# A change to a kernel

A Trainium2 kernel in raw Bass. Each change is traced through the code before it is run; then its result is given, and at the end why.

## The inputs

From the reference program:

~~~python
kernel_name = 'mk_macaron_d1_jaxref_r4_3b79d4'
_drawn_inputs = setup_inputs
def setup_inputs(seed: int=0):
    np.random.seed(seed)
    _w = jnp.asarray
    def _L0_attn_setup():
        import jax, jax.numpy as jnp
        import numpy as np
        from jax import lax
        B, T, HID, NH = (4, 512, 256, 16)
        D = HID // NH
        LN_EPS = 1e-05
        NORM_EPS = 1e-06
        key = jax.random.key(seed)
        ks = jax.random.split(key, 3)
        s = 0.02
        return {'x': jax.random.normal(ks[0], (B, T, HID), jnp.float32), 'ln_g': jnp.ones((HID,), jnp.float32), 'ln_b': jnp.zeros((HID,), jnp.float32), 'w_qkvb': jax.random.normal(ks[1], (HID, 4 * HID), jnp.float32) * s, 'b_qkvb': jnp.zeros((4 * HID,), jnp.float32), 'w_out': jax.random.normal(ks[2], (HID, HID), jnp.float32) * s, 'b_out': jnp.zeros((HID,), jnp.float32)}
    _L0_attn_in = _L0_attn_setup()
    def _L0_ffn_setup():
        import jax, jax.numpy as jnp
        import numpy as np
        D_IN, D_HID = (256, 1024)
        def _ternary(key, shape):
            return jax.random.randint(key, shape, -1, 2).astype(jnp.float32)
        def _tlin(x, w, s):
            return jnp.einsum('bsi,oi->bso', x, w) * s
        key = jax.random.key(seed)
        ks = jax.random.split(key, 12)
        inv = lambda fan: 1.0 / np.sqrt(fan).astype(np.float32)
        return {'x': jax.random.normal(ks[0], (4, 512, D_IN), dtype=jnp.float32), 'w1_w': _ternary(ks[1], (D_HID, D_IN)), 'w1_s': jax.random.uniform(ks[2], (D_HID,), dtype=jnp.float32) * inv(D_IN), 'w2_w': _ternary(ks[3], (D_HID, D_IN)), 'w2_s': jax.random.uniform(ks[4], (D_HID,), dtype=jnp.float32) * inv(D_IN), 'h1_w': _ternary(ks[5], (D_HID, D_HID)), 'h1_s': jax.random.uniform(ks[6], (D_HID,), dtype=jnp.float32) * inv(D_HID), 'h2_w': _ternary(ks[7], (D_HID, D_HID)), 'h2_s': jax.random.uniform(ks[8], (D_HID,), dtype=jnp.float32) * inv(D_HID), 'w3_w': _ternary(ks[9], (D_IN, D_HID)), 'w3_s': jax.random.uniform(ks[10], (D_IN,), dtype=jnp.float32) * inv(D_HID)}
    _L0_ffn_in = _L0_ffn_setup()
    _d = {'L0_attn_x': _L0_attn_in['x'], 'L0_attn_ln_g': _L0_attn_in['ln_g'], 'L0_attn_ln_b': _L0_attn_in['ln_b'], 'L0_attn_w_qkvb': _L0_attn_in['w_qkvb'], 'L0_attn_b_qkvb': _L0_attn_in['b_qkvb'], 'L0_attn_w_out': _L0_attn_in['w_out'], 'L0_attn_b_out': _L0_attn_in['b_out'], 'L0_ffn_w1_w': _L0_ffn_in['w1_w'], 'L0_ffn_w1_s': _L0_ffn_in['w1_s'], 'L0_ffn_w2_w': _L0_ffn_in['w2_w'], 'L0_ffn_w2_s': _L0_ffn_in['w2_s'], 'L0_ffn_h1_w': _L0_ffn_in['h1_w'], 'L0_ffn_h1_s': _L0_ffn_in['h1_s'], 'L0_ffn_h2_w': _L0_ffn_in['h2_w'], 'L0_ffn_h2_s': _L0_ffn_in['h2_s'], 'L0_ffn_w3_w': _L0_ffn_in['w3_w'], 'L0_ffn_w3_s': _L0_ffn_in['w3_s']}
    _x0 = _d['L0_attn_x']
    _d['L0_attn_x'] = jax.random.normal(jax.random.fold_in(jax.random.key(seed), 1), (4, 1024, 256), dtype=_x0.dtype)
    del _x0
    return _d
def setup_inputs(seed=0):
    import zlib
    import numpy as np
    out = dict(_drawn_inputs(seed))
    spreads = {'L0_attn_ln_g': (1.0, 0.2),
     'L0_attn_ln_b': (0.0, 0.1),
     'L0_attn_b_qkvb': (0.0, 0.1),
     'L0_attn_b_out': (0.0, 0.1)}
    factors = {}
    for name, (base, spread) in spreads.items():
        noise = np.random.default_rng([zlib.crc32(name.encode()), seed]).standard_normal(out[name].shape)
        drawn = base * np.exp(spread * noise) if base else spread * noise
        out[name] = jnp.asarray(drawn.astype(out[name].dtype))
    for name, factor in factors.items():
        out[name] = (out[name] * factor).astype(out[name].dtype)
    return out
~~~

## The kernel

This version passes the check below. Parts that the changes do not touch are left out, as marked.

~~~python
from contextlib import ExitStack
import concourse.bass as bass
from concourse import mybir
F32 = mybir.dt.float32
F16 = mybir.dt.float16
ALU = mybir.AluOpType
ACT = mybir.ActivationFunctionType
AX = mybir.AxisListType
P = 128
B, T, HID = 4, 1024, 256
NH, D = 16, 16
FF = 1024
LN_EPS = 1e-5
NORM_EPS = 1e-6
KT_IN = HID // P
KT_FF = FF // P
SLAB_T = 128
SLABS = T // SLAB_T
N = B * SLAB_T
C = 16
CH = SLAB_T // C
HP = P // D
QUADS = P // 32
GB = KT_IN * B
GP = GB // 2
ITEMS = GP * CH
RUNS = 2 * ITEMS
COLS = KT_IN * N
HALVES = 2
HCH = CH // HALVES
HRUNS = RUNS // HALVES
RING = 4
PAR = {}
for _name, _n in (("w1_s", KT_FF), ("w2_s", KT_FF), ("h1_s", KT_FF), ("h2_s", KT_FF), ("w3_s", KT_IN),
                  ("ln_g", KT_IN), ("ln_b", KT_IN), ("b_qkvb", 4 * KT_IN), ("b_out", KT_IN)):
    PAR[_name] = (sum(n for _, n in PAR.values()), _n)
NPAR = sum(n for _, n in PAR.values())
W_AT = {}
for _name, _n in (("w1", KT_IN * FF), ("w2", KT_IN * FF), ("h1", KT_FF * FF), ("h2", KT_FF * FF), ("w3", KT_FF * HID)):
    W_AT[_name] = (sum(n for _, n in W_AT.values()), _n)
W_COLS = sum(n for _, n in W_AT.values())
# ... lines 42 to 44 left out
W_DONE = {name: -(-(at + n) // W_PIECE) for name, (at, n) in W_AT.items()}
KK = [(t, t) for t in range(1, C)]
QK = [(t, t + 1) for t in range(C)]
KK_AT = [HRUNS * t * (t - 1) // 2 for t in range(C + 1)]
DOTS = HALVES * (len(KK) + len(QK))
DOT_KK = [h * len(KK) for h in range(HALVES)]
DOT_QK = [HALVES * len(KK) + h * len(QK) for h in range(HALVES)]
SPLITS = DOT_QK[1] - DOT_KK[1]
PAIR_BUFFERS, HALF_BUFFERS = 4, 3
L2, L3, LO = 2 * KT_FF, 2 * KT_FF + 4 * KT_FF, 2 * KT_FF + 8 * KT_FF
SLOTS = LO + KT_FF
FFN_BANKS = 4
FFN_S, FFN_V = 4 * KT_FF, KT_IN
FFN_U = FFN_S + FFN_V
# ... lines 59 to 73 stand in the diff
E_PROJ = [2, 3, 4, 5, 8, 9, 10, 11]
E_NORM, E_KROOT = 7, 10
E_RETR = [14] + [29 + 16 * c for c in range(CH - 1)]
E_STATE = [E_RETR[0] + 13] + [e + 14 for e in E_RETR[1:]]
E_OUT = 160
LN_B = dict(sum=11, mean=12, square=15, sq_sum=16, var=19, root=25, apply=45, low=47)
LN_NEXT = dict(sum=50, mean=53, square=61, sq_sum=62, var=65, root=109, apply=125, low=127)
LN_ATT = dict(sum=129, mean=131, square=142, sq_sum=143, var=146, root=164, apply=168, y_root=172, low=174)
LN_ATT_FIRST = dict(sum=-18, mean=-15, square=-13, sq_sum=-11, var=-9, root=-4, apply=-2, y_root=4, low=8)
LN_LAST = dict(sum=0, mean=2, square=4, sq_sum=5, var=6, root=8, apply=13, low=13)
LN_SECOND = dict(sum=46, mean=48, square=50, sq_sum=51, var=54, root=60, apply=70, y_root=75, low=80)
QUARTERS = 4
SOLVE_B = {8: "offset", 9: 0, 10: 1, 11: 2, 12: 3}
BESIDE_B = {(1, "d"): "norm"}
# ... lines 88 to 90 left out
BOTH, ONE_FIRST, ONE_LAST = (TICKS, 0, 1, 1), (SLOTS, -18, 20, 18), (SLOTS, 0, 1, 17)
def ticks_of(slot, kind):
    slots, start, head_slots, head_ticks = kind
    def upto(x):
        if x <= head_slots:
            return start + x * head_ticks // head_slots
        rest = TICKS - start - head_ticks
        return start + head_ticks + (x - head_slots) * rest // (slots - head_slots)
    return range(upto(slot), upto(slot + 1))
def is_zero(v):
    return isinstance(v, int) and v == 0
def reads(who, j):
    return ATT_USES[:j + 1].count(who)
def dots_beside(c):
    if 1 <= c < HCH:
        return range(DOT_KK[1] + 5 * (c - 1), DOT_KK[1] + 5 * c)
    if c >= HCH:
        return range(DOT_QK[0] + 4 * (c - HCH), DOT_QK[0] + 4 * (c - HCH) + 4)
    return range(0)
TAKE_STEPS = range(6, C, 2)
PAIR_LEAD = {False: 4, True: 6}
HIGH_LEAD, LOW_LEAD = 4, 3
DOT_TICK = {DOT_KK[0] + i: E_RETR[0] + 2 + 2 * i // 3 for i in range(len(KK))}
# ... lines 114 to 119 stand in the diff
    return [q for q, e in DOT_TICK.items() if e == tick and split in (None, is_split(q))]
def dot(q):
    if q < DOT_QK[0]:
        h, j = divmod(q, len(KK))
        return (False, h) + KK[j]
    h, j = divmod(q - DOT_QK[0], len(QK))
    return (True, h) + QK[j]
def build(nc, x, w, wqkvb, wout, par, out):
    with ExitStack() as ctx:
        def sb(name, shape, dt=F32):
            return ctx.enter_context(nc.sbuf_tensor(name, shape, dt))
        def bank(name):
            return ctx.enter_context(nc.psum_tensor(name, [P, 512], F32))
        def sem(name):
            return ctx.enter_context(nc.semaphore(name))
# ... lines 135 to 145 left out
        quad_ones = sb("quad_ones", [P, QUADS])
        side_ones = sb("side_ones", [P, 2])
        X = sb("X", [P, RING, KT_IN, N])
# ... lines 149 to 157 left out
        hid_lo = [sb(f"hid_lo{i}", [P, KT_FF, N], F16) for i in range(2)]
        KQ = sb("KQ", [P, 2, COLS])
        V = sb("V", [P, COLS])
        beta = sb("beta", [P, COLS])
        U = sb("U", [P, COLS])
        O = sb("O", [P, COLS])
        k_sq = O
        O_in = sb("O_in", [P, COLS])
        k_raw = O_in
        NK = sb("NK", [P, HALVES, KK_AT[C]])
        stage = NK[:, :, :].rearrange("p h n -> p (h n)")
        pairs = sb("pairs", [P, PAIR_BUFFERS, N])
        pairs_hi = sb("pairs_hi", [P, HALF_BUFFERS, N], F16)
        pairs_lo = sb("pairs_lo", [P, HALF_BUFFERS, N], F16)
# ... lines 172 to 193 stand in the diff
        ffn_filled, ffn_read, ffn_added = sem("ffn_filled"), sem("ffn_read"), sem("ffn_added")
        hid_mixed, hid_hi_ready, hid_lo_ready = sem("hid_mixed"), sem("hid_hi_ready"), sem("hid_lo_ready")
        att_filled, att_read_v, att_read_s = sem("att_filled"), sem("att_read_v"), sem("att_read_s")
        att_offset, att_normed, k_rooted, y_inverted, y_rooted = (sem(n) for n in (
# ... lines 198 to 205 stand in the diff
            return par_sb[:, a:a + 1]
        def weight(name, k, m):
            at, n = W_AT[name]
            width = HID if name == "w3" else FF
            a = at + k * width + m * P
            return w_sb[:, a:a + P]
        def slab(s):
            return X[:, bass.ds(s % RING, 1), :, :].rearrange("p s k n -> p (s k) n")
        def both(ap):
            return ap.unsqueeze(1).to_broadcast([P, KT_IN, N])
        def half(ap, h):
            return ap.rearrange("p (g h r t) -> p g h r t", h=HALVES, r=2 * HCH, t=C)[:, :, h, :, :]
        def at_chunk(ap, c):
            return ap.rearrange("p (g c b t) -> p g c b t", c=CH, b=2, t=C)[:, :, c, :, :]
        def packed(ap, n):
            return ap.rearrange("p (g r w) -> p g r w", g=GP, w=n)
        def nk_row(t, c):
            row = NK[:, c // HCH, KK_AT[t]:KK_AT[t + 1]]
# ... lines 224 to 229 stand in the diff
            w = dot(q)[3]
            return buf[:, q % buf.shape[1], 0:HRUNS * w]
        block = ctx.enter_context(nc.Block())
        FIRST, SECOND = (0, 0, 0), (1, 2, 1)
        LAST2, LAST = (2 * SLABS - 2, 0, SLABS - 2), (2 * SLABS - 1, 2, SLABS - 1)
        def calls_of(s):
            return (s * 2, 0, s + 1), (s * 2 + 1, 2, s - 1)
        def run(eng, alone, iteration, norm_only):
            second = (1, 1, "ffn1", 1, 0)
            alone(FIRST, (0, 0, "ffn1", 0, 0), second)
            iteration(0, ONE_FIRST, SECOND, None, ((2, 0, "att", None, 0), None, (3, 2, "ffn1", 2, 1), None))
            norm_only((4, 1, "att", None, 1))
            with eng.Fori(1, SLABS - 2) as s:
                a, b = calls_of(s)
# ... lines 244 to 250 left out
        def squares(job):
            ys = job[4]
            return gate if isinstance(ys, int) and ys == SLABS else xn
        def in_order(s, kind, a, b, jobs, attention, ln, ffn, lag=0):
            calls = [c for c in (a, b) if c]
            for slot in range(kind[0]):
                for tick in ticks_of(slot, kind):
                    for job, at in zip(jobs, (LN_ATT_FIRST, LN_B if a else LN_LAST, LN_NEXT, LN_ATT)):
                        if job:
                            for part in [p for p, e in at.items() if e == tick]:
# ... lines 261 to 268 left out
        def by_itself(call, job, second, ln, ffn, lag=0):
            whole_norm(job, ln)
            for k in range(SLOTS):
                if second:
                    for part in [p for p, e in LN_SECOND.items() if e == k]:
# ... lines 274 to 277 left out
        def _(sp):
            def load(s, slot):
                sp.dma_start(X[:, bass.ds(slot, 1), :, :], x[:, bass.ds(s, 1), :, :]).then_inc(x_loaded, 16)
            def store(s, slot):
                sp.dma_start(out[:, bass.ds(s, 1), :, :], X[:, bass.ds(slot, 1), :, :]).then_inc(stored, 16)
            def stage_piece(i):
                if i >= W_STAGES:
                    sp.wait_ge(w_ready, i - W_STAGES + 1)
# ... lines 286 to 304 left out
                sp.wait_ge(x_loaded, s * 16 + 16 * RING)
                load(s + RING, s % RING)
            for s in range(SLABS - RING, SLABS):
                sp.wait_ge(ffn_added, ((2 * s + 3 if s < SLABS - 2 else SLABS + s) + 1) * FFN_V)
                store(s, s % RING)
            sp.wait_ge(stored, 16 * SLABS)
        @block.gpsimd
        def _(pool):
            pool.memset(average[:, :], 1.0 / HID).then_inc(masks_ready, 1)
            pool.memset(head_ones[:, :], 1.0).then_inc(masks_step, 1)
            pool.wait_ge(masks_step, 1)
            view = head_ones[:, :].rearrange("p (h i) -> p h i", i=D)
            pool.affine_select(out=view, in_=view, compare_op=ALU.is_ge, fill=0.0, base=0,
                               pattern=[[-D, HP], [0, D]], channel_multiplier=1).then_inc(masks_step, 1)
# ... lines 319 to 325 stand in the diff
                i, s, kind, n, _ = job
                if part == "sum":
                    if kind == "ffn1":
                        pool.wait_ge(x_loaded, s * 16 + 16)
                    elif kind == "ffn2":
                        pool.wait_ge(att_read_v, (s + 1) * AV)
                    else:
                        pool.wait_ge(ffn_added, (s + 1) * FFN_V if isinstance(s, int) and s < 2 else (s * 2 - 1) * FFN_V)
                    if not is_zero(i):
                        pool.wait_ge(ln_normed, i * 1)
                    pool.tensor_tensor(feature_sum.unsqueeze(1), slab(s)[:, 0:1, :], slab(s)[:, 1:2, :], ALU.add).then_inc(ln_summed, 1)
                if part == "sq_sum":
                    pool.wait_ge(ln_squared, i * 1 + 1)
                    sq = squares(job)
                    pool.tensor_tensor(feature_sum, sq[:, 0, :], sq[:, 1, :], ALU.add).then_inc(ln_sq_summed, 1)
                if part == "low" and kind != "att":
                    pool.wait_ge(ln_hi, n * 1 + 1)
                    pool.tensor_tensor(xn_lo[:, :, :], xn[:, :, :], xn_hi[:, :, :], ALU.subtract).then_inc(ln_lo, 1)
                if part == "low" and kind == "att":
                    pool.wait_ge(y_rooted, s * 1 + 1)
                    pool.tensor_tensor(xc[:, :, :], xc[:, :, :], both(roots[:, 0, :]), ALU.mult).then_inc(y_scaled, 1)
                    pool.wait_ge(y_scaled, s * 1 + 1)
                    resid = slab(s + RING)
                    pool.tensor_tensor(resid, resid, xc[:, :, :], ALU.add).then_inc(y_added, 1)
            def low(n, u):
                layer, m = divmod(u, KT_FF)
                pool.wait_ge(hid_hi_ready, n * UNITS + (u + 1))
                pool.tensor_tensor(hid_lo[layer % 2][:, m, :], hid[:, u % 3, :], hid_hi[layer % 2][:, m, :],
                                   ALU.subtract).then_inc(hid_lo_ready, 1)
            def ffn(call, k):
                n, _, _ = call
                if k < L2 and k % 2:
                    m = k // 2
                    pool.wait_ge(ffn_read, n * FFN_S + (2 * m + 2))
                    pool.tensor_tensor(hid[:, m % 3, :], hid[:, m % 3, :], gate[:, m % 2, :], ALU.mult).then_inc(hid_mixed, 1)
                    if m >= 1:
                        low(n, m - 1)
                elif k == L2:
                    low(n, KT_FF - 1)
                elif L2 <= k < LO and k % 8 == 7:
                    u = KT_FF + (k - L2) // 8 * 2
                    low(n, u)
                    low(n, u + 1)
            def make_pairs(s, q):
                of_q, h, t, w = dot(q)
                if q == 0:
                    pool.wait_ge(k_ready, s * KT_IN + KT_IN)
                if q >= PAIR_BUFFERS:
# ... lines 374 to 386 stand in the diff
                    pool.wait_ge(dstate_ready, s * CH + c)
                pool.wait_ge(k_turned, s * CH + (c + 1))
                keys = KTr[:, c % 2, :, :].unsqueeze(2)
                pool.tensor_tensor(Kz[:, :, :].rearrange("p g (q w) -> p g q w", w=32),
                                   keys.to_broadcast([P, GP, QUADS, 32]),
                                   quad_ones[:, :].unsqueeze(1).unsqueeze(3).to_broadcast([P, GP, QUADS, 32]),
                                   ALU.mult).then_inc(kz_ready, 1)
            def attention(s, e):
                for q in dots_at(e + LOW_LEAD, True):
                    low_pairs(s, q)
                for split, lead in PAIR_LEAD.items():
                    for q in dots_at(e + lead, split):
                        make_pairs(s, q)
                for c in range(CH):
                    if e == E_RETR[c] + 6:
# ... lines 402 to 408 left out
        def _(act):
            act.wait_ge(par_loaded, 16)
            act.mul(w3_half[:, :], par_sb[:, PAR["w3_s"][0]:PAR["w3_s"][0] + KT_IN], 0.5).then_inc(consts_ready, 1)
            act.mul(ln_gain[:, :], par_sb[:, PAR["ln_g"][0]:PAR["ln_g"][0] + KT_IN],
                    (1.0 + LN_EPS) ** -0.5).then_inc(consts_ready, 1)
            act.wait_ge(consts_ready, 2)
            def ln(part, job):
# ... lines 416 to 427 left out
                if part == "apply":
# ... lines 429 to 433 left out
                    else:
                        act.copy(xn_hi[:, :, :], xn[:, :, :]).then_inc(ln_hi, 1)
            def high(n, u):
# ... lines 437 to 439 left out
                act.copy(hid_hi[layer % 2][:, m, :], hid[:, u % 3, :]).then_inc(hid_hi_ready, 1)
# ... lines 441 to 466 left out
                    for i in range(2):
                        act.wait_ge(ffn_read, n * FFN_S + (KT_FF + u + i + 1))
                        high(n, u + i)
            def project(s, i):
                j, use = PROJ[i], U_PROJ[i]
                which, g = divmod(j, KT_IN)
                cols = slice(g * N, (g + 1) * N)
                ps = att_bank[use % ATT_BANKS][:, :]
                dest = (KQ[:, 1, cols], k_raw[:, cols], V[:, cols], beta[:, cols])[which]
                act.wait_ge(att_filled, s * ATT_U + (use + 1))
                if which == 1:
                    act.activation(k_sq[:, cols], ps, ACT.Square, bias=p("b_qkvb", j))
                act.activation(dest, ps, ACT.Sigmoid if which == 3 else ACT.Identity, bias=p("b_qkvb", j)).then_inc(att_read_s, 1)
# ... lines 480 to 486 stand in the diff
                    high_pairs(s, q)
                for i in range(len(PROJ)):
                    if e == E_PROJ[i] + 1:
                        project(s, i)
                if e == E_KROOT:
# ... lines 492 to 500 stand in the diff
                in_order(s, kind, a, b, jobs, attention, ln, ffn, ACT_LAG)
            run(act, alone, iteration, lambda job: whole_norm(job, ln))
        @block.vector
        def _(dve):
            dve.wait_ge(masks_ready, 2)
            of_head = head_ones[:, :].rearrange("p (q b w) -> p q b w", b=2, w=D)[:, :, :, 0]
            nc.vector.tensor_reduce(quad_ones[:, :], of_head, AX.X, ALU.add).then_inc(side_ready, 1)
            nc.vector.tensor_reduce(side_ones[:, :], of_head.rearrange("p q b -> p b q"), AX.X, ALU.add).then_inc(side_ready, 1)
            nc.vector.tensor_scalar(head_minus[:, :], head_ones[:, :], -1.0, None, ALU.mult).then_inc(side_ready, 1)
# ... lines 510 to 517 stand in the diff
                nc.vector.tensor_copy(w_sb[:, i * W_PIECE:(i + 1) * W_PIECE], stage[:, a:a + W_PIECE]).then_inc(w_ready, 1)
            def ln_center(job):
                i, s, _, _, ys = job
                if not is_zero(ys):
                    dve.wait_ge(y_added, ys * 1)
                dve.wait_ge(ln_filled, i * 2 + 1)
                nc.vector.tensor_tensor(xc[:, :, :], slab(s), both(ln_bank[:, :]), ALU.subtract).then_inc(ln_read, 1)
            def ln_offset(job):
                i, s, kind, _, _ = job
                dve.wait_ge(ln_filled, i * 2 + 2)
                if kind == "att":
                    nc.vector.tensor_scalar(roots[:, 1, :], ln_bank[:, :], LN_EPS * LN_EPS / (1 + LN_EPS), None, ALU.add).then_inc(att_offset, 1)
                nc.vector.tensor_scalar(roots[:, 0, :], ln_bank[:, :], LN_EPS, None, ALU.add).then_inc(ln_read, 1)
            def ln_recip(job, quarter=None):
# ... lines 532 to 538 left out
                if quarter is not None:
                    r = r[:, quarter * N // QUARTERS:(quarter + 1) * N // QUARTERS]
                done = nc.vector.reciprocal(r, r)
                if quarter in (None, QUARTERS - 1):
                    done.then_inc(ln_inverted, 1)
            def ln_invert(job):
                ln_offset(job)
                ln_recip(job)
            def ln_part(job, part):
                if isinstance(part, str):
                    dict(center=ln_center, offset=ln_offset, invert=ln_invert, norm=ln_norm)[part](job)
                else:
                    ln_recip(job, part)
            def ln_norm(job):
# ... lines 553 to 559 stand in the diff
                    dve.wait_ge(ln_read, i * 2 + 2)
                    nc.vector.reciprocal(roots[:, 0, :], roots[:, 0, :]).then_inc(y_inverted, 1)
            def ffn_out(call):
                n, off, s = call
                xs = slab(s)
                for m in range(KT_IN):
                    j = FFN_S + m
                    dve.wait_ge(ffn_filled, n * FFN_U + (j + 1))
                    nc.vector.scalar_tensor_tensor(xs[:, m, :], ffn_ps(off, j), w3_half[:, m:m + 1],
                                                   xs[:, m, :], ALU.mult, ALU.add).then_inc(ffn_added, 1)
            def use(s, j):
                dve.wait_ge(att_filled, s * ATT_U + (j + 1))
                return att_bank[j % ATT_BANKS]
            def key_invert(s):
                for g in range(KT_IN):
                    ps = use(s, U_NORM + g)
                    nc.vector.tensor_scalar(k_sq[:, g * N:(g + 1) * N], ps[:, :], NORM_EPS * NORM_EPS, None, ALU.max).then_inc(att_read_v, 1)
                dve.wait_ge(att_read_v, s * AV + reads("V", U_NORM + 1))
                nc.vector.reciprocal(k_sq[:, :], k_sq[:, :]).then_inc(att_step, 1)
            def key_scale(s):
                dve.wait_ge(k_rooted, s * 1 + 1)
                for g in range(KT_IN):
                    cols = slice(g * N, (g + 1) * N)
                    nc.vector.tensor_tensor(KQ[:, 0, cols], k_raw[:, cols], k_sq[:, cols], ALU.mult).then_inc(k_ready, 1)
# ... lines 584 to 590 stand in the diff
                                            ALU.mult).then_inc(att_read_v, 1)
# ... lines 592 to 598 stand in the diff
            def chunk(s, c, beside, call, job):
                count = [STEP_KNORM + c * CHUNK_STEPS]
                def step(ins):
                    count[0] += 1
                    ins.then_inc(att_step, 1)
# ... lines 604 to 634 stand in the diff
                        ffn_out(call)
# ... lines 636 to 662 stand in the diff
                xs = slab(s)
                for m in range(KT_IN):
                    ps = use(s, U_OUT + m)
                    nc.vector.scalar_tensor_tensor(xs[:, m, :], ps[:, :], p("b_out", m), xs[:, m, :],
                                                   ALU.add, ALU.add).then_inc(att_read_v, 1)
                if att_job:
                    ln_norm(att_job)
            def alone(call, job, second):
                ln_center(job)
                ln_invert(job)
                ln_norm(job)
                if second:
                    for i in range(W_PIECES):
                        convert(i)
# ... lines 677 to 684 left out
            def iteration(s, kind, a, b, jobs):
# ... lines 686 to 697 left out
                dve.wait_ge(att_read_s, s * AS + 6)
                for c in range(CH):
# ... lines 700 to 708 left out
        def _(pe):
# ... lines 710 to 729 left out
            def ffn(call, k, starting=False):
                n, off, _ = call
                def loaded(name):
                    if starting:
                        pe.wait_ge(w_ready, W_DONE[name])
                if k < L2:
# ... lines 736 to 741 left out
                    for kk in range(KT_IN):
                        for part, v in enumerate((xn_hi, xn_lo)):
                            mm = nc.tensor.matmul(ffn_ps(off, k), weight(name, kk, m), v[:, kk, :],
                                                  start=kk == 0 and part == 0, stop=kk == KT_IN - 1 and part == 1)
                    mm.then_inc(ffn_filled, 1)
# ... lines 747 to 756 left out
                for i in range(2):
                    j = 2 * KT_FF + layer * KT_FF + 2 * pair + i
                    for part, v in enumerate((hid_hi[layer % 2], hid_lo[layer % 2])):
                        mm = nc.tensor.matmul(ffn_ps(off, j), weight(name, kk, 2 * pair + i), v[:, kk, :],
                                              start=kk == 0 and part == 0, stop=kk == KT_FF - 1 and part == 1)
                    if kk == KT_FF - 1:
                        mm.then_inc(ffn_filled, 1)
            def att_use(s, j):
                i = j - ATT_BANKS
                if i >= 0:
                    if ATT_USES[i] == "V":
                        pe.wait_ge(att_read_v, s * AV + reads("V", i))
                    else:
                        pe.wait_ge(att_read_s, s * AS + reads("S", i))
                elif not is_zero(s):
                    pe.wait_ge(att_read_v, s * AV + (i + 1))
                return att_bank[j % ATT_BANKS]
            def project(s, i):
                ps, j = att_use(s, U_PROJ[i]), PROJ[i]
                for k in range(KT_IN):
                    mm = nc.tensor.matmul(ps[:, :], wqkvb_sb[:, k, j * P:(j + 1) * P], xn[:, k, :], start=k == 0, stop=k == KT_IN - 1)
# ... lines 778 to 784 stand in the diff
                    nc.tensor.matmul(ps[:, 0:w], ones[:, :], pair(pairs_lo, q), start=False, stop=True).then_inc(att_filled, 1)
                    return
                ones = head_ones if dot(q)[0] else head_minus
                nc.tensor.matmul(ps[:, 0:w], ones[:, :], pair(pairs, q), start=True, stop=True).then_inc(att_filled, 1)
            def retrieve(s, c):
# ... lines 790 to 805 stand in the diff
                for m in range(KT_IN):
                    ps = att_use(s, U_OUT + m)
                    for k in range(KT_IN):
                        mm = nc.tensor.matmul(ps[:, :], wout_sb[:, k, m * P:(m + 1) * P], O[:, k * N:(k + 1) * N], start=k == 0, stop=k == KT_IN - 1)
                    mm.then_inc(att_filled, 1)
            def attention(s, e):
                for i in range(len(PROJ)):
                    if e == E_PROJ[i]:
                        if i == 0:
                            pe.wait_ge(att_normed, s * KT_IN + KT_IN)
                        project(s, i)
                if e == E_NORM:
                    pe.wait_ge(att_read_s, s * AS + KT_IN)
                    for g in range(KT_IN):
                        ps = att_use(s, U_NORM + g)
                        nc.tensor.matmul(ps[:, :], head_ones[:, :], k_sq[:, g * N:(g + 1) * N], start=True, stop=True).then_inc(att_filled, 1)
                for c in range(CH):
                    if e == E_RETR[c]:
                        retrieve(s, c)
                    if e == E_STATE[c]:
                        update(s, c)
                for q in dots_at(e):
                    dots(s, q)
                if e == E_OUT:
                    att_out(s)
            def alone(call, job, second):
                by_itself(call, job, second, ln, lambda c, k: ffn(c, k, second is not None))
            def iteration(s, kind, a, b, jobs):
                if is_zero(s):
                    pe.wait_ge(att_w_loaded, 32)
# ... lines 836 to 841 stand in the diff
    import concourse.bacc as bacc
    from concourse.bass_utils import run_bass_kernel_spmd
    def of(name):
        return np.asarray(inputs["L0_" + name])
    def rows(a):
        return np.ascontiguousarray(a.reshape(-1, P, a.shape[-1]).transpose(1, 0, 2))
    x = of("attn_x").reshape(2, 2, SLABS, CH, C, KT_IN, P)
    x = np.ascontiguousarray(x.transpose(6, 2, 5, 0, 3, 1, 4)).reshape(P, SLABS, KT_IN, N)
    vectors = {"w1_s": "ffn_w1_s", "w2_s": "ffn_w2_s", "h1_s": "ffn_h1_s", "h2_s": "ffn_h2_s", "w3_s": "ffn_w3_s",
               "ln_g": "attn_ln_g", "ln_b": "attn_ln_b", "b_qkvb": "attn_b_qkvb", "b_out": "attn_b_out"}
    weights = {"w1": "ffn_w1_w", "w2": "ffn_w2_w", "h1": "ffn_h1_w", "h2": "ffn_h2_w", "w3": "ffn_w3_w"}
    arrays = {
        "x": x,
        "w": np.ascontiguousarray(np.concatenate([rows(of(weights[n]).T).reshape(P, -1) for n in W_AT], axis=1)),
# ... lines 856 to 859 left out
    args = [nc.dram_tensor(f"in_{n}", list(a.shape), F32, kind="ExternalInput").ap() for n, a in arrays.items()]
    out = nc.dram_tensor("out", list(x.shape), F32, kind="ExternalOutput").ap()
    build(nc, *args, out)
    r = run_bass_kernel_spmd(nc, [{f"in_{n}": a for n, a in arrays.items()}], core_ids=[0])
    y = np.asarray(r.results[0]["out"]).reshape(P, SLABS, KT_IN, 2, CH, 2, C)
    return np.ascontiguousarray(y.transpose(3, 5, 1, 4, 6, 2, 0)).reshape(B, T, HID)
~~~

## The check

Each version is built for the chip and then run in the instruction-level simulator with its race detector on. The run must end, and the outputs must be finite and agree with the reference within bounds. A version can fail by a data race, a semaphore race, a deadlock, NaN or inf, wrong values, a read of memory that it has not written, or a refusal by the build. The simulator fills memory that was never written with NaN and refuses most reads of bytes that still belong to an earlier tile.

## Change 1, to the kernel above

~~~diff
--- before.py
+++ after.py
@@ -59,15 +59,11 @@
 UNITS = 3 * KT_FF
 ATT_BANKS = 2
 PROJ = [2, 3, 0, 1, 6, 7, 4, 5]
-ATT_USES = "SSSS" + "VV" + "SSSS" + "V" * DOTS + "VV"
 U_PROJ = [0, 1, 2, 3, 6, 7, 8, 9]
 U_NORM = 4
-U_DOTS = 10
-U_OUT = U_DOTS + DOTS
-ATT_U = len(ATT_USES)
-AV, AS = ATT_USES.count("V"), ATT_USES.count("S")
+U_SCAN = 10
 STEP_KNORM = 1
-CHUNK_STEPS = 2 + 2 * (C - 1) + 1
+CHUNK_STEPS = 2 + 2 * (C - 1)
 ATT_STEPS = STEP_KNORM + CH * CHUNK_STEPS + 1
 TICKS = 2 * SLOTS
 ACT_LAG, POOL_LAG = 2, 3
@@ -114,6 +110,17 @@
 for _c in range(CH):
     DOT_TICK.update({q: E_RETR[_c] + 3 + 3 * i // 2 for i, q in enumerate(dots_beside(_c))})
 DOT_TICK.update({DOT_QK[1] + i: E_STATE[-1] + 2 + i for i in range(len(QK))})
+U_DOT, U_RETR = {}, {}
+for _e in range(TICKS):
+    for _c in range(CH):
+        if _e == E_RETR[_c]:
+            U_RETR[_c] = U_SCAN + len(U_DOT) + len(U_RETR)
+    for _q in [q for q, e in DOT_TICK.items() if e == _e]:
+        U_DOT[_q] = U_SCAN + len(U_DOT) + len(U_RETR)
+U_OUT = U_SCAN + DOTS + CH
+ATT_USES = "SSSS" + "VV" + "SSSS" + "".join("S" if j in U_RETR.values() else "V" for j in range(U_SCAN, U_OUT)) + "VV"
+ATT_U = len(ATT_USES)
+AV, AS = ATT_USES.count("V"), ATT_USES.count("S")
 def is_split(q):
     return DOT_KK[1] <= q < DOT_QK[1]
 def dots_at(tick, split=None):
@@ -172,22 +179,19 @@
         qk_u = sb("qk_u", [P, N])
         KTr = sb("KTr", [P, 2, GP, 32])
         Kz = sb("Kz", [P, GP, P])
-        UTr = sb("UTr", [P, GP, 32])
         Uz = sb("Uz", [P, GP, 2, 32])
         terms = sb("terms", [P, C, GB, C])
-        resid = sb("resid", [P, GB, C])
-        state = sb("state", [P, GB, 32])
         state_bd = sb("state_bd", [P, GB, P])
         ffn_bank = [bank(f"ffn_bank{i}") for i in range(FFN_BANKS)]
         ln_bank = bank("ln_bank")
         att_bank = [bank(f"att_bank{i}") for i in range(ATT_BANKS)]
         state_bank = bank("state_bank")
-        retr_ps = state_bank[:, 0:GB * 2 * C]
-        dstate_ps = state_bank[:, 256:512]
+        state_ps = state_bank[:, 0:GB * 32]
+        u_ps = state_bank[:, 256:512]
         x_loaded, par_loaded, att_w_loaded, w_staged, stored = (sem(n) for n in (
             "x_loaded", "par_loaded", "att_w_loaded", "w_staged", "stored"))
-        masks_step, masks_ready, side_ready, consts_ready, state_zeroed, w_ready = (sem(n) for n in (
-            "masks_step", "masks_ready", "side_ready", "consts_ready", "state_zeroed", "w_ready"))
+        masks_step, masks_ready, side_ready, consts_ready, u_zeroed, w_ready = (sem(n) for n in (
+            "masks_step", "masks_ready", "side_ready", "consts_ready", "u_zeroed", "w_ready"))
         ln_summed, ln_filled, ln_read, ln_squared, ln_sq_summed, ln_inverted, ln_rooted, ln_normed = (sem(n) for n in (
             "ln_summed", "ln_filled", "ln_read", "ln_squared", "ln_sq_summed", "ln_inverted", "ln_rooted", "ln_normed"))
         ln_hi, ln_lo = sem("ln_hi"), sem("ln_lo")
@@ -198,8 +202,8 @@
             "att_offset", "att_normed", "k_rooted", "y_inverted", "y_rooted"))
         y_scaled, y_added, k_ready, k_turned, pairs_made, pairs_hi_ready, pairs_ready, kz_ready = (sem(n) for n in (
             "y_scaled", "y_added", "k_ready", "k_turned", "pairs_made", "pairs_hi_ready", "pairs_ready", "kz_ready"))
-        retr_ready, resid_ready, q_saved, u_turned, u_ready, dstate_ready, state_ready = (sem(n) for n in (
-            "retr_ready", "resid_ready", "q_saved", "u_turned", "u_ready", "dstate_ready", "state_ready"))
+        resid_ready, resid_taken, u_ready, u_saved, dstate_ready, state_ready = (sem(n) for n in (
+            "resid_ready", "resid_taken", "u_ready", "u_saved", "dstate_ready", "state_ready"))
         att_step, o_ready = sem("att_step"), sem("o_ready")
         def p(name, j):
             a = PAR[name][0] + j
@@ -224,6 +228,9 @@
             return row.rearrange("p (g c b t) -> p g c b t", c=HCH, b=2, t=t)[:, :, c % HCH, :, :]
         def four(ap):
             return ap.rearrange("p (g b) t -> p g b t", b=2)
+        def retr(c):
+            return att_bank[U_RETR[c] % ATT_BANKS][:, 0:GB * 2 * C].rearrange("p (g w) -> p g w", w=2 * C)
+        u_view = u_ps.rearrange("p (g n t) -> p g n t", n=4, t=C)[:, :, 0::3, :]
         def ffn_ps(off, j):
             return ffn_bank[(off + j) % FFN_BANKS][:, :]
         def pair(buf, q):
@@ -319,7 +326,6 @@
             pool.wait_ge(masks_step, 2)
             pool.affine_select(out=view, in_=view, compare_op=ALU.is_ge, fill=0.0, base=D - 1,
                                pattern=[[D, HP], [0, D]], channel_multiplier=-1).then_inc(masks_ready, 1)
-            pool.memset(state[:, :, :], 0.0).then_inc(state_zeroed, 1)
             pool.memset(state_bd[:, :, :], 0.0).then_inc(state_ready, 1)
             pool.wait_ge(side_ready, 5)
             def ln(part, job):
@@ -374,13 +380,13 @@
                     if is_split(q - PAIR_BUFFERS):
                         pool.wait_ge(pairs_ready, s * DOTS + (q - PAIR_BUFFERS + 1))
                     else:
-                        pool.wait_ge(att_filled, s * ATT_U + (U_DOTS + q - PAIR_BUFFERS + 1))
+                        pool.wait_ge(att_filled, s * ATT_U + (U_DOT[q - PAIR_BUFFERS] + 1))
                 later = half(KQ[:, 1 if of_q else 0, :], h)[:, :, :, t:t + 1].to_broadcast([P, GP, 2 * HCH, w])
                 pool.tensor_tensor(packed(pair(pairs, q), w), later, half(KQ[:, 0, :], h)[:, :, :, 0:w], ALU.mult).then_inc(pairs_made if is_split(q) else pairs_ready, 1)
             def low_pairs(s, q):
                 pool.wait_ge(pairs_hi_ready, s * SPLITS + (q - DOT_KK[1] + 1))
                 if is_split(q - HALF_BUFFERS):
-                    pool.wait_ge(att_filled, s * ATT_U + (U_DOTS + q - HALF_BUFFERS + 1))
+                    pool.wait_ge(att_filled, s * ATT_U + (U_DOT[q - HALF_BUFFERS] + 1))
                 pool.tensor_tensor(pair(pairs_lo, q), pair(pairs, q), pair(pairs_hi, q), ALU.subtract).then_inc(pairs_ready, 1)
             def make_kz(s, c):
                 if c >= 1:
@@ -480,7 +486,7 @@
             def high_pairs(s, q):
                 act.wait_ge(pairs_made, s * SPLITS + (q - DOT_KK[1] + 1))
                 if is_split(q - HALF_BUFFERS):
-                    act.wait_ge(att_filled, s * ATT_U + (U_DOTS + q - HALF_BUFFERS + 1))
+                    act.wait_ge(att_filled, s * ATT_U + (U_DOT[q - HALF_BUFFERS] + 1))
                 act.copy(pair(pairs_hi, q), pair(pairs, q)).then_inc(pairs_hi_ready, 1)
             def attention(s, e):
                 for q in dots_at(e + HIGH_LEAD, True):
@@ -492,9 +498,9 @@
                     act.wait_ge(att_step, s * ATT_STEPS + STEP_KNORM)
                     act.activation(k_sq[:, :], k_sq[:, :], ACT.Sqrt).then_inc(k_rooted, 1)
                 for c in range(CH):
-                    if e == E_RETR[c] + 5:
-                        act.wait_ge(resid_ready, s * CH + (c + 1))
-                        act.copy(at_chunk(O[:, :], c), four(retr_ps.rearrange("p (g w) -> p g w", w=2 * C)[:, :, C:2 * C])).then_inc(q_saved, 1)
+                    if e == E_RETR[c] + 2:
+                        act.wait_ge(resid_taken, s * CH + (c + 1))
+                        act.copy(at_chunk(O[:, :], c), four(retr(c)[:, :, C:2 * C])).then_inc(att_read_s, 1)
             def alone(call, job, second):
                 by_itself(call, job, second, ln, ffn, ACT_LAG)
             def iteration(s, kind, a, b, jobs):
@@ -510,8 +516,8 @@
             nc.vector.tensor_copy(head_ones16[:, :], head_ones[:, :]).then_inc(side_ready, 1)
             nc.vector.tensor_scalar(head_minus16[:, :], head_ones[:, :], -1.0, None, ALU.mult).then_inc(side_ready, 1)
             dve.wait_ge(consts_ready, 2)
-            dve.wait_ge(state_zeroed, 1)
             dve.wait_ge(side_ready, 5)
+            nc.vector.memset(u_ps, 0.0).then_inc(u_zeroed, 1)
             def convert(i):
                 a = i % W_STAGES * W_PIECE
                 dve.wait_ge(w_staged, 16 * (i + 1))
@@ -553,7 +559,7 @@
                 i, s, kind, _, ys = job
                 dve.wait_ge(ln_rooted, i * 1 + 1)
                 if not is_zero(ys):
-                    dve.wait_ge(att_read_s, ys * AS)
+                    dve.wait_ge(att_read_s, ys * AS - CH)
                 r = roots[:, 1 if kind == "att" else 0, :]
                 nc.vector.tensor_tensor(xn[:, :, :], xc[:, :, :], both(r), ALU.mult).then_inc(ln_normed, 1)
                 if kind == "att":
@@ -584,7 +590,7 @@
                 dve.wait_ge(k_ready, s * KT_IN + KT_IN)
             def take_dots(s, q):
                 of_q, h, t, w = dot(q)
-                ps = packed(use(s, U_DOTS + q)[:, 0:HRUNS * w], w)
+                ps = packed(use(s, U_DOT[q])[:, 0:HRUNS * w], w)
                 if not of_q:
                     nc.vector.tensor_tensor(packed(NK[:, h, KK_AT[t]:KK_AT[t + 1]], w), ps,
                                             half(beta[:, :], h)[:, :, :, t:t + 1].to_broadcast([P, GP, 2 * HCH, w]),
@@ -592,7 +598,7 @@
                     return
                 buf = half(V[:, :], 0)[:, :, :, 0:w] if q % 2 else packed(qk_u[:, 0:HRUNS * w], w)
                 nc.vector.tensor_tensor(buf, ps, half(U[:, :], h)[:, :, :, 0:w], ALU.mult).then_inc(att_read_v, 1)
-                dve.wait_ge(att_read_v, s * AV + reads("V", U_DOTS + q))
+                dve.wait_ge(att_read_v, s * AV + reads("V", U_DOT[q]))
                 summed = nc.vector.tensor_reduce(half(O_in[:, :], h)[:, :, :, t], buf, AX.X, ALU.add)
                 if q == DOTS - 1:
                     summed.then_inc(att_step, 1)
@@ -604,31 +610,30 @@
                 def last_step():
                     dve.wait_ge(att_step, s * ATT_STEPS + count[0])
                 if c == HCH:
-                    dve.wait_ge(att_read_v, s * AV + reads("V", U_DOTS + DOT_KK[c // HCH] + len(KK) - 1))
+                    dve.wait_ge(att_read_v, s * AV + reads("V", U_DOT[DOT_KK[c // HCH] + len(KK) - 1]))
                 if c == 0:
-                    dve.wait_ge(att_read_s, s * AS + AS)
+                    dve.wait_ge(att_read_s, s * AS + len(PROJ))
                     dve.wait_ge(y_added, s * 1 + 1)
                 dots = list(dots_beside(c))
                 if c >= 2:
                     dve.wait_ge(kz_ready, s * CH + (c - 1))
                 nc.vector.transpose(KTr[:, c % 2, :, :], at_chunk(KQ[:, 0, :], c).rearrange("p g b t -> p g (b t)")).then_inc(k_turned, 1)
-                dve.wait_ge(retr_ready, s * CH + (c + 1))
-                retr = retr_ps.rearrange("p (g w) -> p g w", w=2 * C)[:, :, 0:C]
-                nc.vector.tensor_tensor(four(resid[:, :, :]), at_chunk(V[:, :], c), four(retr), ALU.subtract).then_inc(resid_ready, 1)
+                resid = retr(c)[:, :, 0:C]
+                dve.wait_ge(att_filled, s * ATT_U + (U_RETR[c] + 1))
+                nc.vector.tensor_tensor(four(resid), at_chunk(V[:, :], c), four(resid), ALU.subtract).then_inc(resid_ready, 1)
                 dve.wait_ge(resid_ready, s * CH + (c + 1))
                 heads = terms[:, :, :, 0].rearrange("p t g -> p g t")
-                step(nc.vector.tensor_tensor(four(heads), four(resid[:, :, :]), at_chunk(beta[:, :], c), ALU.mult))
-                u = at_chunk(U[:, :], c)
-                last_step()
-                step(nc.vector.tensor_copy(u[:, :, :, 0], four(terms[:, 0, :, 0:1])[:, :, :, 0]))
+                nc.vector.tensor_tensor(four(heads), four(resid), at_chunk(beta[:, :], c), ALU.mult).then_inc(resid_taken, 1)
+                dve.wait_ge(resid_taken, s * CH + (c + 1))
+                step(nc.vector.tensor_copy(u_view[:, :, :, 0], four(terms[:, 0, :, 0:1])[:, :, :, 0]))
                 for t in range(1, C):
                     if c == 0:
                         take_dots(s, DOT_KK[0] + t - 1)
-                        dve.wait_ge(att_read_v, s * AV + reads("V", U_DOTS + DOT_KK[0] + t - 1))
+                        dve.wait_ge(att_read_v, s * AV + reads("V", U_DOT[DOT_KK[0] + t - 1]))
                     last_step()
-                    step(nc.vector.tensor_tensor(four(terms[:, t, :, 1:t + 1]), nk_row(t, c), u[:, :, :, 0:t], ALU.mult))
+                    step(nc.vector.tensor_tensor(four(terms[:, t, :, 1:t + 1]), nk_row(t, c), u_view[:, :, :, 0:t], ALU.mult))
                     last_step()
-                    step(nc.vector.tensor_reduce(u[:, :, :, t], four(terms[:, t, :, 0:t + 1]), AX.X, ALU.add))
+                    step(nc.vector.tensor_reduce(u_view[:, :, :, t], four(terms[:, t, :, 0:t + 1]), AX.X, ALU.add))
                     if job and t in SOLVE_B:
                         ln_part(job, SOLVE_B[t])
                     if call and t == OUT_STEP:
@@ -636,27 +641,23 @@
                     if dots and t in TAKE_STEPS:
                         take_dots(s, dots.pop(0))
                 last_step()
-                nc.vector.transpose(UTr[:, :, :], u.rearrange("p g b t -> p g (b t)")).then_inc(u_turned, 1)
-                dve.wait_ge(u_turned, s * CH + (c + 1))
-                nc.vector.tensor_tensor(Uz[:, :, :, :], UTr[:, :, :].unsqueeze(2).to_broadcast([P, GP, 2, 32]),
-                                        side_ones[:, :].unsqueeze(1).unsqueeze(3).to_broadcast([P, GP, 2, 32]),
-                                        ALU.mult).then_inc(u_ready, 1)
+                nc.vector.transpose(Uz[:, :, :, :].rearrange("p g b w -> p (g b w)"), u_ps).then_inc(u_ready, 1)
                 for q in dots:
                     take_dots(s, q)
                 beside("d")
                 dve.wait_ge(dstate_ready, s * CH + (c + 1))
-                step(nc.vector.tensor_tensor(state[:, :, :], state[:, :, :], dstate_ps.rearrange("p (g w) -> p g w", w=32), ALU.add))
-                last_step()
                 nc.vector.tensor_tensor(state_bd[:, :, :].rearrange("p g (q w) -> p g q w", w=32),
-                                        state[:, :, :].unsqueeze(2).to_broadcast([P, GB, QUADS, 32]),
+                                        state_ps.rearrange("p (g w) -> p g w", w=32).unsqueeze(2).to_broadcast([P, GB, QUADS, 32]),
                                         head_ones[:, :].rearrange("p (q w) -> p q w", w=32).unsqueeze(1).to_broadcast([P, GB, QUADS, 32]),
                                         ALU.mult).then_inc(state_ready, 1)
+                nc.vector.tensor_copy(at_chunk(U[:, :], c), u_view).then_inc(u_saved, 1)
+                dve.wait_ge(u_saved, s * CH + (c + 1))
                 beside("r")
             def att_out(s, att_job):
                 for q in range(DOT_QK[1], DOTS):
                     take_dots(s, q)
                 dve.wait_ge(att_step, (s + 1) * ATT_STEPS)
-                dve.wait_ge(q_saved, s * CH + CH)
+                dve.wait_ge(att_read_s, s * AS + AS)
                 nc.vector.tensor_tensor(O[:, :], O[:, :], O_in[:, :], ALU.add).then_inc(o_ready, 1)
                 if att_job:
                     ln_invert(att_job)
@@ -778,7 +779,7 @@
                 mm.then_inc(att_filled, 1)
             def dots(s, q):
                 pe.wait_ge(pairs_ready, s * DOTS + (q + 1))
-                ps, w = att_use(s, U_DOTS + q), HRUNS * dot(q)[3]
+                ps, w = att_use(s, U_DOT[q]), HRUNS * dot(q)[3]
                 if is_split(q):
                     ones = head_ones16 if dot(q)[0] else head_minus16
                     nc.tensor.matmul(ps[:, 0:w], ones[:, :], pair(pairs_hi, q), start=True, stop=False)
@@ -790,16 +791,17 @@
                 if c == 0:
                     pe.wait_ge(k_ready, s * KT_IN + KT_IN)
                 pe.wait_ge(state_ready, s * CH + (c + 1))
+                ps = att_use(s, U_RETR[c])
                 for g in range(GB):
                     cols = KQ[:, :, :].rearrange("p w (i n) -> p w i n", n=32)[:, :, (g // 2) * CH + c, (g % 2) * C:(g % 2 + 1) * C]
-                    mm = nc.tensor.matmul(retr_ps[:, g * 2 * C:(g + 1) * 2 * C], state_bd[:, g, :], cols, start=True, stop=True)
-                mm.then_inc(retr_ready, 1)
+                    mm = nc.tensor.matmul(ps[:, g * 2 * C:(g + 1) * 2 * C], state_bd[:, g, :], cols, start=True, stop=True)
+                mm.then_inc(att_filled, 1)
             def update(s, c):
                 pe.wait_ge(kz_ready, s * CH + (c + 1))
                 pe.wait_ge(u_ready, s * CH + (c + 1))
-                pe.wait_ge(q_saved, s * CH + (c + 1))
                 for g in range(GP):
-                    mm = nc.tensor.matmul(dstate_ps[:, g * 64:(g + 1) * 64], Kz[:, g, :], Uz[:, g, :, :].rearrange("p b w -> p (b w)"), start=True, stop=True)
+                    mm = nc.tensor.matmul(state_ps[:, g * 64:(g + 1) * 64], Kz[:, g, :], Uz[:, g, :, :].rearrange("p b w -> p (b w)"),
+                                          start=False, stop=True, skip_group_check=True)
                 mm.then_inc(dstate_ready, 1)
             def att_out(s):
                 pe.wait_ge(o_ready, s * 1 + 1)
@@ -836,6 +838,9 @@
                 in_order(s, kind, a, b, jobs, attention, ln, ffn)
             pe.wait_ge(masks_ready, 2)
             pe.wait_ge(side_ready, 5)
+            pe.wait_ge(u_zeroed, 1)
+            pe.wait_ge(state_ready, 1)
+            nc.tensor.matmul(state_ps, state_bd[:, 0, :], state_bd[:, 0:2, :].rearrange("p g w -> p (g w)"), start=True, stop=True)
             run(pe, alone, iteration, lambda job: whole_norm(job, ln))
 def kernel(**inputs):
     import numpy as np
~~~

### Trace

1. The diff in order.
   - Constants: `U_DOTS` and the old `ATT_USES` go. `U_SCAN = 10` arrives, and `CHUNK_STEPS` becomes `2 + 2 * (C - 1)`.
   - `U_DOT`, `U_RETR`, `U_OUT`, `ATT_USES`, `AV`, `AS` are rebuilt from the ticks.
   - `UTr`, `resid`, `state` are dropped. `state_bank` now holds `state_ps` (columns 0-255) and `u_ps` (256-511).
   - Semaphores: `state_zeroed`, `retr_ready`, `q_saved`, `u_turned` leave; `u_zeroed`, `resid_taken`, `u_saved` enter.
   - Retrieval goes to `att_bank`, and `u` is solved in PSUM through `u_view`.
   - Pool, ACT and PE waits are re-indexed with `U_DOT`. The ACT copy of the retrieval moves from `+5` to `+2` and increments `att_read_s`.
   - DVE adds a memset of `u_ps`. `ln_norm` waits `ys * AS - CH`.
   - `chunk` is rewritten: in-place residual, direct transpose into `Uz`, a copy into `U`.
   - `update` accumulates with `start=False`. PE zeroes `state_ps` once at the start.

2. Use numbering. C=16, CH=8, HCH=4, 15 KK and 16 QK pairs per half, so DOTS=62. `E_RETR` = 14, 29, 45, ..., 125. Dots 0-14 fall at ticks 16 to 25, dots 15-19 at 32 to 38, dots 30-33 from 80, and dots 46-61 at 141 to 156. Ticks are monotone in q, so `U_RETR[0]`=10, `U_DOT[0]`=11, `U_DOT[14]`=25, `U_RETR[1]`=26. `U_OUT`=10+62+8=80, ATT_U=82, AV=2+62+2=66, AS=8+8=16. PE issues `retrieve` before `dots` within a tick, as the numbering loop does. `att_filled` counts match.

3. Can an `att_bank` be overwritten while the retrieval is still in use? Use 12 (dot 1) is in the same bank as use 10. `att_use` sees `ATT_USES[10]` = "S" and waits `att_read_s` at 9. That is the ACT copy, itself behind `act.wait_ge(resid_taken, ...)`, which follows the DVE read of `resid`. The in-place DVE write and both reads therefore precede the matmul. Use 10 itself waits for use 8 (`att_read_s` 7). Closed.

4. Does `ys * AS - CH` still protect `xn`? For ys=1 it is 8: eight projections of slab 0 read out, hence all matmuls that read `xn` are complete. The first chunk's `s * AS + len(PROJ)` is the same 8. `att_out` waits `s * AS + AS` = 16 for the O copies. Consistent.

5. Operand rules. The subtract takes `V` from SBUF and `resid` from PSUM; `heads` takes PSUM and `beta`; the term product takes `nk_row` (SBUF) and `u_view` (PSUM); `state_bd` takes `state_ps` and `head_ones`. Each has one PSUM tensor input, which the Trainium skill's PSUM page requires of VectorE, and all PSUM writes are fp32.

6. The layout of `Uz`. `u_view` has 4 groups of 64 columns and picks n=0 and n=3, so b=0 sits in columns 0-15 and b=1 in columns 48-63. The memset leaves 16-47 zero. Transposing each 32x32 block puts b=0 in rows 0-15 of block 0 and b=1 in rows 16-31 of block 1, equal to the old product with `side_ones`. `u_ps` is fully written by `memset(u_ps, 0.0)`, so nothing unwritten is read.

7. Accumulation bits. The opening matmul, `start=True` on 256 columns with zero operands, follows `u_zeroed` and `state_ready` at 1. It clears the bank's bits and sets those of `state_ps`. By the PSUM page, later writes without the start flag add there. DVE writes to `u_ps` leave bits alone. Values accumulate as intended.

8. Does PE collide with DVE in `state_bank`? `update` waits `u_ready`, raised by the transpose, the last DVE touch before `dve.wait_ge(dstate_ready, ...)`. Between the two, DVE does only dots (`att_bank`) and `beside` work. Reads of `state_ps` and the copy to `U` come after `dstate_ready`. The next `update` needs the next transpose, which follows `u_saved`. No overlap.

9. The `att_step` ledger must be recounted, because `step(...)` wrappers were removed. Old chunk: `heads` 1, copy 1, loop t=1..15 twice each 30, `state` add 1, total 33. The old constant was 2+30+1=33, in agreement, so the left-out lines add nothing to it. New chunk: `heads` now ends with `.then_inc(resid_taken, 1)`, no step; the copy into `u_view` is 1; the loop 30; the `state` add is gone. `Uz`, `state_bd` and `U` increment other semaphores. Total 31. The new constant is 2+30=32.

10. By hand, slab 0. `key_invert` sets `att_step` to 1. Chunk 0: `count = [STEP_KNORM + 0]` = 1; the copy makes count 2 and semaphore 2; the 30 loop steps make both 32. Every `last_step()` there is met, including the one before the transpose. Chunk 1: `count` = 1 + 1*32 = 33 while the semaphore is 32. The copy makes count 34 and semaphore 33. At t=1, `last_step()` waits for `att_step` at 0*258+34 = 34.

11. Could another increment supply the missing one? Other increments of `att_step` are `key_invert` (once per slab) and the reduce for `q == DOTS - 1`, in `att_out` after all chunks. Both sit on the DVE queue, the latter behind the blocked wait. `beside` is passed in from lines left out, but it cannot reach the local `step`, and step 9's old total leaves it no share. The wait for 34 is never met.

12. What follows: DVE stops in chunk 1 of slab 0, so `u_ready` for chunk 1 is not raised. PE blocks in `update(0, 1)` on `u_ready` at 2, and Pool and ACT stall behind them. The final `stored` count is not reached.

13. Weighing: buffer moves, bank order and zero-state setup hold as traced, and no race or NaN was found before chunk 1. The miscount is certain on every schedule: 31 increments against a stride of 32. The forecast is that execution would stop with DVE waiting on `att_step`, a deadlock.

Verdict before the run: it deadlocks (chance of passing: 3 in 100).

### Result

The version deadlocked.

~~~text
DeadlockException: Deadlock detected!
simulate(): machine quiescent with 30 timeline(s) still parked — deadlock:
  core 0 I-14229: parked on SemWait { wait: SyncWait { sync_type: semaphore, id: 123, ant_name: Some("ffn_added"), wait_mode: sem_ge_reg, wait_value: None, wait_reg: Some("SP_tmp_101") }, receive_overhead_ns: 0 }
  core 0 I-2460: parked on SemWait { wait: SyncWait { sync_type: semaphore, id: 127, ant_name: Some("att_filled"), wait_mode: sem_ge_imm, wait_value: Some(30), wait_reg: None }, receive_overhead_ns: 8 }
  core 0 I-334: parked on SemWait { wait: SyncWait { sync_type: semaphore, id: 140, ant_name: Some("pairs_hi_ready"), wait_mode: sem_ge_imm, wait_value: Some(6), wait_reg: None }, receive_overhead_ns: 8 }
  core 0 I-4605: parked on SemWait { wait: SyncWait { sync_type: semaphore, id: 149, ant_name: Some("att_step"), wait_mode: sem_ge_imm, wait_value: Some(34), wait_reg: None }, receive_overhead_ns: 7 }
[cut]
~~~

## Trying a fix

Steps 9 and 10 found this fault: the `att_step` wait parked at 34 is chunk 1's first `last_step()`, and one chunk raises 31 against a stride of 32. `CHUNK_STEPS` must equal those 31; `ATT_STEPS` derives from it and then gives the 250 raised per slab.

~~~diff
--- before.py
+++ after.py
@@ -64,5 +64,5 @@
 U_SCAN = 10
 STEP_KNORM = 1
-CHUNK_STEPS = 2 + 2 * (C - 1)
+CHUNK_STEPS = 1 + 2 * (C - 1)
 ATT_STEPS = STEP_KNORM + CH * CHUNK_STEPS + 1
 TICKS = 2 * SLOTS
~~~

Chunk 1 now starts its count at 32, the value the semaphore holds, and its first loop wait is for 33, which the copy supplies. Per slab, 1 + 8 * 31 + 1 = 250 matches `ATT_STEPS`, so `att_out` and the next slab line up. The remaining risk is what the deadlock hid: the ordering of the earlier ACT copy against left-out work beside the chunks, or the PSUM accumulation over later chunks. The printed waits cover both, so a pass is likely. Chance of passing: 88 in 100.

The patched version passed the check.

The patched version passed, so the run confirms the stride of 31 and the 250 increments per slab in the simulator, with its race detector on; the patched version was not run on a chip. The patch cures the fault: it changes one constant, adds no wait, and gives up no part of the change. `ATT_STEPS` derives from that constant, so the printed lines show no other place to mend.

## Why change 1 failed

A greater-or-equal wait above the reachable count never ends; the code decides this case. Before the change, the steps on `heads` and `state` brought each chunk to 33, the old stride, so every `last_step()` could be met. A chip would hang too (not run), since the Trainium skill's page on debugging hangs names an unsatisfiable semaphore wait as a cause.

The trace in hindsight. Steps 9 and 10 decided it. Step 11 closed the other sources of `att_step`; its remark on `beside` leans on the old total of 33, since that code is left out. Recounted: ATT_U 82, AV 66, AS 16, `U_RETR[1]` 26, and 258 for the failing `ATT_STEPS`; all agree. One step is false in a detail: step 12 has PE block in `update(0, 1)` on `u_ready`. Dot 17 has use 29 and comes at tick 35, before that update at `E_STATE[1]` = 43; its `att_use` waits for DVE to read dot 15 (use 27), which `chunk` takes only at t=6, after the blocked wait at t=1. PE therefore stops no later than `dots(0, 17)`, and the message's wait on `att_filled` at 30, which is `U_DOT[17] + 1`, shows that this matmul never completed. The verdict does not rest on it. The pass of the patched version settles, for the simulator only, the doubts closed in steps 3, 4, 6, 7 and 8: bank reuse, the `ys * AS - CH` wait, the `Uz` layout, the accumulation onto `state_ps`, and the sharing of `state_bank`.

To carry over. When a change adds, removes or redirects semaphore increments inside a loop whose waits use a per-trip stride, recount the increments of one trip against the stride constant and run the second trip's first wait by hand.
